# A change to a kernel

A Trainium2 kernel in raw Bass. Each change is traced through the code before it is run; then its result is given, and at the end why.

## The inputs

The reference program's inputs, by name, type and shape:

~~~text
x: float32 [64, 64, 1024]
itok_B_8_3872: int32 [64]
itok_B_0_7: int32 [64]
itok_B_0_2: int32 [64]
condB_codebook: float32 [64]
L0_cond_log_dt: float32 [64]
L0_cond_C: float32 [64, 64, 2]
L0_cond_log_A_real: float32 [64, 64]
L0_cond_A_imag: float32 [64, 64]
L0_cond_D: float32 [64]
L1_cond_W: float32 [1024, 1024]
L1_cond_Wr: float32 [8, 1024]
L1_cond_A: float32 [8, 16, 1024]
L1_cond_B: float32 [8, 1024, 16]
L2_cond_W: float32 [1024, 1024]
L2_cond_lora_A: float32 [5, 1024, 32]
L2_cond_lora_B_w: float32 [1024, 32]
L3_cond_weight: float32 [1024, 1024]
L3_cond_scale_log: float32 [1024, 8, 1]
L3_cond_lora_A: float32 [64, 1024]
L3_cond_lora_B: float32 [1024, 64]
~~~

## The kernel

This version passes the check below. Parts that the changes do not touch are left out, as marked.

~~~python
from contextlib import ExitStack
import math
import concourse.bass as bass
from concourse import mybir
F32 = mybir.dt.float32
F32R = mybir.dt.float32r
I32 = mybir.dt.int32
U32 = mybir.dt.uint32
ALU = mybir.AluOpType
ACT = mybir.ActivationFunctionType
AX_X = mybir.AxisListType.X
P = 128
BANK = 512
MAGIC = 12582912.0
LN2_HI, LN2_LO = 0.693145751953125, 1.42860682030941723e-6
TWO_PI = (6.28125, 0.0019350051879882812, 3.0199157663446e-07)
BIG = 3.0e38
def resid_stack_kernel(nc, x, lengths, languages, labels, codebook, log_dt, C_ri, log_A_real, A_imag, D_skip,
                       W1, Wr, A_lang, B_lang, W2, A_lab, B_lab, W3, scale_log, A3_lora, B3_lora, out):
    B, H, L = x.shape
    N = A_imag.shape[1]
    NC = L // P
    E, R, _ = A_lang.shape
    ER = E * R
    NL, _, RL = A_lab.shape
    LR = NL * RL
    R3 = A3_lora.shape[0]
    K_CODES = codebook.shape[0]
    HB = 2
    TILES = H // HB
    SPAN = 32
    LOWC = ER + E + LR
    C_H, C_LOG, C_LOW = L, L + ER, L + ER + E
    MW = L + LOWC
    EW = L + ER
    KP = 2 * P
    PARTS = P // SPAN
    MULT = SPAN + 2 * PARTS + 2
    assert (B, N, ER, LR, HB * B, L // SPAN) == (64, 64, 128, 160, P, SPAN)
    MT = EW // P
    kpad = nc.dram_tensor("kpad", [H, 2, KP], F32, kind="Internal").ap()
    cursor = [(nc.sbuf_base + 31) // 32 * 32]
    def place(name, shape, dt, at=None):
        off = cursor[0] if at is None else at
        size = 4 * math.prod(shape[1:])
        t = nc.alloc_sbuf_tensor_at(name, shape, dt, offset=off)
        cursor[0] = off + (size + 31) // 32 * 32
        return t
    QUARTERS = 4
    QO = L // QUARTERS
    QT_TILES = QO // P
    QCOLS = QT_TILES * L
    ident = place("ident", [P, P], F32)
    iota = place("iota", [P, K_CODES], F32)
    mask = place("mask", [P, NC, B], I32)
    langbias = place("langbias", [P, E], F32)
    labsel = place("labsel", [P, NL], F32)
# ... lines 58 to 74 left out
    Bw3 = place("Bw3", [P, NC, 3 * RL], F32)
    A3 = [place("A3a", [P, NC, QO], F32)]
    region_q = cursor[0]
    vq = place("vq", [P, QT_TILES, L], F32)
    dq = [place(f"dq{n}", [P, QT_TILES, L], F32) for n in range(2)]
    step_t = place("step_t", [P, 2, 1024], F32)
    qq = [place(f"quant{q}", [P, QT_TILES, L], F32) for q in range(QUARTERS)]
    tau = place("tau", [P, K_CODES + 1], F32)
    cb = place("cb", [P, K_CODES], F32)
# ... lines 84 to 88 left out
    half_pi = place("half_pi", [P, 1], F32)
    scale3 = place("scale3", [P, NC, NC], F32)
    inv_scale3 = place("inv_scale3", [P, NC, NC], F32)
    assert cursor[0] <= nc.sbuf_usable_end, cursor[0]
    E1 = place("E1", [P, NC, EW], F32, at=region_m)
    A2 = place("A2", [P, NC, L], F32)
# ... lines 95 to 97 left out
    A3hh = place("A3hh", [2 * R3, L], F32R)
    A3lo = place("A3lo", [2 * R3, L], F32R)
    assert cursor[0] <= region_carry, (cursor[0], region_carry)
# ... lines 101 to 107 stand in the diff
    C_U, C_W, C_CHUNK = slice(SPAN, SPAN + PARTS), slice(SPAN + PARTS, SPAN + 2 * PARTS), SPAN + 2 * PARTS
    theta = place("theta", [P, H, MULT], F32, at=region_q)
    turns = place("turns", [P, H, MULT], F32)
# ... lines 111 to 122 left out
    Vt = place("Vt", [P, H, SPAN], F32, at=region_q - 4 * NC * QO)
    nat = place("nat", [H, 16, N], F32, at=region_carry + 4 * 2 * EW)
    logs = place("logs", [H, 1 + N], F32)
# ... lines 126 to 133 stand in the diff
    len_i = place("len_i", [P, B], I32)
    len_f = place("len_f", [P, B], F32)
    ids_i = place("ids_i", [P, 2], I32)
    ids_f = place("ids_f", [P, 2], F32)
    lidx = place("lidx", [P, NC, B], F32)
    zpad = place("zpad", [H, 2, P], F32)
    cbw = place("cbw", [P, 4, K_CODES], F32)
    cbs = place("cbs", [P, 4], F32)
    codesT = place("codesT", [K_CODES, 3, P], F32)
    sel = place("sel", [K_CODES, K_CODES], F32)
    assert cursor[0] <= region_carry + 4 * NC * EW
    CB = NC * B
    SB = CB - B
# ... lines 147 to 150 left out
    QB = place("QB", [P, HB, PARTS, SPAN], F32, at=at_quant3)
# ... lines 152 to 167 left out
    SL_ROWS = NC // HB
# ... lines 169 to 178 left out
    assert cursor[0] <= region_lowrank + 4 * NC * QO, (cursor[0], region_lowrank)
    with ExitStack() as ctx:
        bank = [ctx.enter_context(nc.psum_tensor(f"bank{n}", [P, BANK], F32)) for n in range(8)]
# ... lines 182 to 188 stand in the diff
            sem("consts_ready"), sem("pool_step"), sem("bw_ready"), sem("e1_ready"), sem("a2_ready"))
        dve_step, act_step, stage_full, stage_free = sem("dve_step"), sem("act_step"), sem("stage_full"), sem("stage_free")
        places_ready, sel_ready, early_done = sem("places_ready"), sem("sel_ready"), sem("early_done")
        nat_rem, nat_sin, nat4_ready = sem("nat_rem"), sem("nat_sin"), sem("nat4_ready")
        tab_rem, tab_sin, tab_pow, tab_out = sem("tab_rem"), sem("tab_sin"), sem("tab_pow"), sem("tab_out")
        exp_ready, exp_done, cols_ready, a3_pad = sem("exp_ready"), sem("exp_done"), sem("cols_ready"), sem("a3_pad")
        kern_full, kern_taken, kernT_full = sem("kern_full"), sem("kern_taken"), sem("kernT_full")
        kf_ready, kh_ready, kl_ready = sem("kf_ready"), sem("kh_ready"), sem("kl_ready")
        b3_hi, b3_lo = sem("b3_hi"), sem("b3_lo")
        quant_init, quant_done, v_used = sem("quant_init"), sem("quant_done"), sem("v_used")
        qt_full, qt_free, a3_ready = sem("qt_full"), sem("qt_free"), sem("a3_ready")
        m_full, m_taken, m_lo, lowrank_hi, lowrank_lo = sem("m_full"), sem("m_taken"), sem("m_lo"), sem("lowrank_hi"), sem("lowrank_lo")
        passed = {e: sem(f"waits_passed_{e}") for e in ("dve", "pool")}
        def hold(eng, name):
# ... lines 203 to 225 stand in the diff
            return max([k + 1 for k in range(n) if m_bank(k) is m_bank(n)], default=0)
        def stage(j):
            return bank[jobno[j] % 2]
# ... lines 229 to 265 left out
        with nc.Block() as block:
            @block.sync
            def _(sp):
                def store(i):
                    for hh in range(HB):
                        sp.dma_start(bass.AP(out.tensor, (HB * i + hh) * L, [[H * L, B], [1, L]]),
                                     O[hh * B:(hh + 1) * B, :]).then_inc(out_stored, 16)
                def load_q(i):
                    sp.wait_ge(xq_done, HB * i)
                    load_x(i, X, x_loaded)
                def load_T(i):
                    sp.wait_ge(xT_done, HB * i)
                    load_x(i, XT, xt_loaded)
# ... lines 279 to 311 stand in the diff
                sp.wait_ge(consts_ready, 1)
                sp.dma_start(kpad[:, :, 0:P], zpad[:, :, :]).then_inc(kpad_stored, 16)
                sp.dma_start(Drow[:, :], D_skip.rearrange("(a h) -> a h", a=1)).then_inc(ld_d, 16)
                for it in range(NC):
                    sp.dma_start(LA[:, it, :, :], A_lab[:, it * P:(it + 1) * P, :].rearrange("l i r -> i l r")).then_inc(ld_la, 16)
                def next_w3(q):
                    for t in range(QT_TILES):
                        sp.wait_ge(v_used, QT_TILES * (q - 1) + t + 1)
# ... lines 320 to 354 left out
            def _(pool):
# ... lines 356 to 381 left out
                def c_lo(i):
                    pool.wait_ge(ch_done, i + 1)
                    pool.tensor_tensor(Cl[:, :, :].rearrange("p h (k m) -> p h k m", k=PARTS), QC[:, :, :, :],
                                       Ch[:, :, :].bitcast(F32).rearrange("p h (k m) -> p h k m", k=PARTS), ALU.subtract).then_inc(cl_done, 1)
                n_step = [0]
                def step(ins):
                    n_step[0] += 1
# ... lines 389 to 396 stand in the diff
                                                     (iota[:, :], [[1, K_CODES]], 0, 0), (lidx[:, :, :], [[P, NC], [0, B]], 0, 1)):
                    pool.iota(t, pattern=pattern, base=base, channel_multiplier=multiplier, allow_small_or_imprecise_dtypes=True)
# ... lines 399 to 431 stand in the diff
                        pool.wait_ge(lowrank_hi, 3)
                        pool.tensor_tensor(Ml[:, :, C_H:C_LOW], AT[:, :, :], Mh[:, :, C_H:C_LOW].bitcast(F32), ALU.subtract).then_inc(lowrank_lo, 1)
                        pool.tensor_tensor(Ml[:, :, C_LOW:MW], LAp[:, 0:NC, :], Mh[:, :, C_LOW:MW].bitcast(F32), ALU.subtract).then_inc(lowrank_lo, 1)
                        pool.tensor_tensor(BLl[:, :], LAp[:, NC, :], BLh[:, :].bitcast(F32), ALU.subtract).then_inc(lowrank_lo, 1)
                    elif name == "a3" and which[0] == which[1]:
                        q = which[0]
                        pool.wait_ge(stage_free, jobno[j] + 1)
# ... lines 439 to 441 left out
                    elif name == "m":
                        q, mt = which
                        n = mno[j]
                        pool.wait_ge(m_taken, n + 1)
                        rows, hi, lo = m_parts(q, mt)
                        if mt == MT:
                            rows = slice(2 * RL, 3 * RL)
                            lo = hi = hi[2 * RL:3 * RL, :]
                            pool.wait_ge(m_lo, n)
                            pool.wait_ge(a3_ready, QT_TILES * min(q + 2, QUARTERS))
# ... lines 452 to 459 stand in the diff
                            pool.wait_ge(qb_step, Q_STEPS)
                        elif j == ("m", LAST_Q, 4):
                            pool.wait_ge(tab_out, 1)
# ... lines 463 to 481 left out
            def _(pe):
# ... lines 483 to 576 left out
                def several(j, count, one):
                    if jobno[j] >= 2:
                        pe.wait_ge(stage_free, jobno[j] - 1)
# ... lines 580 to 590 stand in the diff
                        pe.wait_ge(b3_lo, 2)
                        pe.wait_ge(a3_pad, 1)
                    o = (q * QT_TILES + t) * P
# ... lines 594 to 596 left out
                def w2t(ot, half):
# ... lines 598 to 601 left out
                def codes_t():
# ... lines 603 to 605 left out
                def codes():
# ... lines 607 to 609 left out
                def nat4_t():
                    pe.wait_ge(nat4_ready, 1)
                    several(("nat4",), 4, lambda ps, n: pe.transpose(ps[:, n * H:(n + 1) * H], nat4[:, n, :], ident[0:H, 0:H]))
                def at(g):
                    if g == 0:
                        pe.wait_ge(ld_rank, 48)
                    several(("at", g), 4, lambda ps, n: pe.transpose(
# ... lines 617 to 632 stand in the diff
                                             start=(it == 0), stop=(it == NC - 1))
                    last.then_inc(qt_full, 1)
                def lap(mt):
                    if mt == 0:
                        pe.wait_ge(ld_la, 16 * NC)
                    several(("lap", mt), NC, lambda ps, it: pe.matmul(
                        ps[:, 0:LR], E1[:, it, mt * P:(mt + 1) * P], LA[:, it, :, :].rearrange("p l r -> p (l r)"),
                        start=(it == 0), stop=(it == NC - 1)))
                def a3(q, n):
                    if n == 0:
# ... lines 643 to 655 stand in the diff
                        last = pe.transpose(bank[3][0:H, k * SPAN:(k + 1) * SPAN], Kt[:, k, :], ident[0:SPAN, 0:SPAN])
                    last.then_inc(kernT_full, 1)
                def m(q, mt):
                    n = mno[("m", q, mt)]
                    if mt == 0:
                        pe.wait_ge(stage_free, jobno[("a3", q, 3)] + 1)
                        pe.wait_ge(a3_ready, QT_TILES * (q + 1))
                        if q == 0:
                            pe.wait_ge(qt_free, NC)
                            pe.wait_ge(bw_ready, 3)
                    if m_before(n):
                        pe.wait_ge(m_taken, m_before(n))
# ... lines 668 to 676 stand in the diff
                    do[name](*which)
                    if j == ("m", LAST_Q, 4):
                        state_transpose(0, first=True)
# ... lines 680 to 686 stand in the diff
                    elif j == ("m", LAST_Q, 8):
                        for hh in range(HB):
                            within(0, hh, first=True)
# ... lines 690 to 703 left out
            def _(act):
# ... lines 705 to 785 left out
                def step(ins):
                    n_step[0] += 1
                    ins.then_inc(act_step, 1)
                    act.wait_ge(act_step, n_step[0])
                def take(j, out, in_, scale=1.0):
                    act.wait_ge(stage_full, jobno[j] + 1)
                    act.activation(out, in_, ACT.Copy, scale=scale).then_inc(stage_free, 1)
                def sines(k):
                    act.wait_ge(tab_rem, k + 1)
                    rows = slice(k * HH, (k + 1) * HH)
# ... lines 796 to 802 left out
                def state_columns():
# ... lines 804 to 808 left out
                    for hh, rows in enumerate((lo_n, hi_n)):
                        for n, (t, scale) in enumerate(((pow_r, 1.0), (pow_i, 1.0), (pow_i, -1.0))):
                            last = act.activation(coef[rows, :, :, n], t[rows, hh:H:HB, C_CHUNK:MULT], ACT.Copy, scale=scale)
                    last.then_inc(cols_ready, 1)
                def kernel_rows():
# ... lines 814 to 819 stand in the diff
                    step(act.activation(nat[:, 4, :], nat[:, 3, :], ACT.Sin, scale=0.5))
                    step(act.activation(nat[:, 5, :], nat[:, 3, :], ACT.Abs))
                    act.activation(nat[:, 6, :], nat[:, 5, :], ACT.Sin, bias=half_pi[0:H, 0:1], scale=-0.5).then_inc(nat_sin, 1)
                def init_quarter(q):
# ... lines 824 to 849 stand in the diff
                        take(j, tabs[:, :, :], stage(j)[:, 0:4 * H].rearrange("p (q h) -> p q h", q=4))
                    elif name == "at":
                        g = which[0]
# ... lines 853 to 855 left out
                    elif name == "qt":
                        kt = which[0]
                        if kt == 2:
                            act.wait_ge(bw_ready, 3)
                            act.wait_ge(kpad_stored, 16)
                            act.wait_ge(early_done, 1)
                        s = 2 + 3 * (kt % 2)
                        act.wait_ge(qt_full, kt + 1)
                        act.activation(QT[:, kt, 0:BANK], bank[s][:, :], ACT.Copy)
                        act.activation(QT[:, kt, BANK:L], bank[s + 1][:, :], ACT.Copy)
# ... lines 866 to 871 stand in the diff
                        if mt == MT - 1:
                            act.wait_ge(stage_free, jobno[j] + 1)
                            act.activation(Mh[:, :, C_H:C_LOW], AT[:, :, :], ACT.Copy).then_inc(lowrank_hi, 1)
                            act.activation(Mh[:, :, C_LOW:MW], LAp[:, 0:NC, :], ACT.Copy).then_inc(lowrank_hi, 1)
                            act.activation(BLh[:, :], LAp[:, NC, :], ACT.Copy).then_inc(lowrank_hi, 1)
# ... lines 877 to 881 left out
                    else:
                        q, mt = which
                        n = mno[j]
                        rows, hi, _ = m_parts(q, mt)
# ... lines 886 to 932 left out
            def _(dve):
# ... lines 934 to 989 left out
                GATE_STEPS, GATE_EARLY = 10, 4
                def gate(i, part):
                    done = [(0, GATE_EARLY)[part]]
                    def step(ins):
                        done[0] += 1
                        ins.then_inc(gate_step, 1)
                        dve.wait_ge(gate_step, GATE_STEPS * i + done[0])
# ... lines 997 to 1074 left out
                def step(ins):
                    n_step[0] += 1
                    ins.then_inc(dve_step, 1)
                    dve.wait_ge(dve_step, n_step[0])
                def exp_to(dst, src, rows, w):
                    t = [ex[0:rows, n, 0:w] for n in range(6)]
                    bits = ex_bits[0:rows, 0:w]
                    step(dve.tensor_scalar(t[0], src, -87.0, 88.0, ALU.max, ALU.min))
                    step(dve.tensor_scalar(t[1], t[0], 1.0 / math.log(2.0), MAGIC, ALU.mult, ALU.add))
                    step(dve.tensor_scalar(t[2], t[1], MAGIC, None, ALU.subtract))
                    step(dve.scalar_tensor_tensor(t[3], t[2], -LN2_HI, t[0], ALU.mult, ALU.add))
                    step(dve.scalar_tensor_tensor(t[4], t[2], -LN2_LO, t[3], ALU.mult, ALU.add))
                    step(dve.tensor_scalar(t[5], t[4], 1.0 / math.factorial(7), None, ALU.mult))
                    for n in range(6, 0, -1):
                        step(dve.scalar_tensor_tensor(t[5], t[5], 1.0 / math.factorial(n), t[4], ALU.add, ALU.mult))
                    step(dve.tensor_scalar(t[5], t[5], 1.0, None, ALU.add))
                    step(dve.tensor_scalar(bits, t[2], 127.0, float(1 << 23), ALU.add, ALU.mult))
                    step(dve.tensor_tensor(dst, t[5], bits.bitcast(F32), ALU.mult))
                def reduce_angle(dst, ang, tmp):
                    step(dve.tensor_scalar(tmp, ang, 1.0 / (2 * math.pi), MAGIC, ALU.mult, ALU.add))
                    step(dve.tensor_scalar(tmp, tmp, MAGIC, None, ALU.subtract))
# ... lines 1096 to 1102 stand in the diff
                step(dve.tensor_scalar(cbs[:, 0:1], cbs[:, 1:2], 1e-8, None, ALU.max))
                step(dve.reciprocal(cbs[:, 1:2], cbs[:, 0:1]))
                step(dve.tensor_scalar(cb[:, :], cb[:, :], cbs[:, 1:2], None, ALU.mult))
                step(dve.tensor_tensor(tau[:, 1:K_CODES], cb[:, 0:K_CODES - 1], cb[:, 1:K_CODES], ALU.add))
# ... lines 1107 to 1125 left out
                step(dve.tensor_copy(n_steps[:, :], a[0:1, K_CODES - 1:K_CODES]))
                dve.tensor_scalar(places, places, 1.0, None, ALU.subtract).then_inc(places_ready, 1)
                for n, (lo_part, raw, hi_part) in enumerate(((B3s[R3:2 * R3, :], B3raw[R3:2 * R3, :], B3s[R3:2 * R3, :]),
# ... lines 1129 to 1148 stand in the diff
                step(dve.scalar_tensor_tensor(nat[:, 9, :], nat[:, 9, :], 1.0, mag, ALU.add, ALU.mult))
                step(dve.tensor_scalar(nat[:, 9, :], nat[:, 9, :], 1.0, None, ALU.subtract))
                step(dve.scalar_tensor_tensor(nat[:, 10, :], sh, 2.0, ch, ALU.mult, ALU.mult))
# ... lines 1152 to 1175 left out
                for s in range(2):
                    cols = slice(s * N, (s + 1) * N)
                    step(dve.tensor_copy(nat4[:, 0, cols], dtA_re))
                    last = dve.tensor_copy(nat4[:, 1, cols], dtA_im)
# ... lines 1180 to 1191 stand in the diff
                step(dve.tensor_copy(held[:, 0:1], cb[:, 0:1]))
                step(dve.tensor_copy(held[:, 1:K_CODES], kept_code[:, 0:K_CODES - 1]))
                step(dve.tensor_tensor(kept_code, kept_code, held, ALU.subtract))
                rise = kept_code
                n_kept = dve.value_load(n_steps[0:1, 0:1], min_val=0, max_val=K_CODES - 1)
                CH = step_t.shape[2]
# ... lines 1198 to 1209 stand in the diff
                        cols = slice(c * CH, (c + 1) * CH)
                        dve.wait_ge(dve_step, at + c + 1)
                        dve.tensor_tensor(qf[:, cols], qf[:, cols], step_t[:, c, :], ALU.add).then_inc(dve_step, 1)
                per = 2 * n_ch
                groups = QT_TILES * NC
                for q in range(QUARTERS):
                    tiles = slice(q * QT_TILES, (q + 1) * QT_TILES)
                    vf, df, qf = (t[:, :, :].rearrange("p t k -> p (t k)") for t in (vq, dq[q % 2], qq[q]))
                    vg, qg = (t[:, :, :].rearrange("p t (g k) -> p (t g) k", g=NC) for t in (vq, qq[q]))
                    inv_g, scale_g = (t[:, tiles, :].rearrange("p t g -> p (t g)").unsqueeze(2).broadcast_to([P, groups, P])
# ... lines 1220 to 1227 left out
                    done = base
                    for bit in reversed(range(BITS)):
                        worth = 1 << bit
# ... lines 1231 to 1243 stand in the diff
                        done += per * worth
                    n_step[0] = base + per * (K_CODES - 1)
# ... lines 1246 to 1256 stand in the diff
                    rows = slice(half * HH, (half + 1) * HH)
                    tb = [P, HH, MULT]
                    step(dve.tensor_tensor(theta[:, rows, :], tabs[:, 1, rows].unsqueeze(2).broadcast_to(tb),
                                           mrow[:, :].unsqueeze(1).broadcast_to(tb), ALU.mult))
                    reduce_angle(rem[:, rows, :], theta[:, rows, :], turns[:, rows, :]).then_inc(tab_rem, 1)
# ... lines 1262 to 1266 left out
                for half in range(2):
                    rows = slice(half * HH, (half + 1) * HH)
# ... lines 1269 to 1274 left out
                    last = dve.tensor_tensor(pow_i[:, rows, :], theta[:, rows, :], mag, ALU.mult)
# ... lines 1276 to 1343 left out
    shape = inputs["x"].shape
# ... lines 1345 to 1348 left out
~~~

## The check

Each version is built for the chip and then run in the instruction-level simulator with its race detector on. The run must end, and the outputs must be finite and agree with the reference within bounds. A version can fail by a data race, a semaphore race, a deadlock, NaN or inf, wrong values, a read of memory that it has not written, or a refusal by the build. The simulator fills memory that was never written with NaN and refuses most reads of bytes that still belong to an earlier tile.

## Change 1, to the kernel above

~~~diff
--- before.py
+++ after.py
@@ -101,7 +101,8 @@
     A3.append(place("A3b", [P, NC, QO], F32, at=region_lowrank))
     m32 = place("m32", [P, 2, QO], F32)
     assert cursor[0] <= after_lowrank
-    B3n = place("B3n", [P, NC, 2, R3], F32, at=region_q + 4 * (5 * QCOLS + 2 * 1024))
+    scale8 = place("scale8", [NC, P * NC], F32, at=region_q + 4 * (4 * QCOLS + 2 * 1024))
+    B3n = place("B3n", [P, NC, R3], F32, at=region_q + 4 * (5 * QCOLS + 2 * 1024))
     B3raw = place("B3raw", [2 * R3, L], F32, at=region_q + 4 * (6 * QCOLS + 2 * 1024))
     A3raw = place("A3raw", [2 * R3, L], F32)
     HH = H // 2
@@ -126,8 +127,10 @@
     exps = place("exps", [H, 1 + N], F32)
     c_in = place("c_in", [H, N, 2], F32)
     nat4 = place("nat4", [H, 4, 2 * N], F32)
-    ex = place("ex", [P, 6, H + 1], F32)
-    ex_bits = place("ex_bits", [P, H + 1], I32)
+    ex = place("ex", [P, 6, H], F32)
+    ex_bits = place("ex_bits", [P, H], I32)
+    nx = place("nx", [H, 7, 1 + N], F32)
+    nx_bits = place("nx_bits", [H, 1 + N], I32)
     A_nat = place("A_nat", [P, L], F32)
     Wr_nat = place("Wr_nat", [E, L], F32)
     BwIn = place("BwIn", [P, NC, RL], F32)
@@ -182,7 +185,8 @@
         def sem(name):
             return ctx.enter_context(nc.semaphore(name))
         ld_kgen, ld_codes, ld_ids, ld_d = sem("ld_kgen"), sem("ld_codes"), sem("ld_ids"), sem("ld_d")
-        ld_b3, ld_rank, ld_w1, ld_blang, ld_la = sem("ld_b3"), sem("ld_rank"), sem("ld_w1"), sem("ld_blang"), sem("ld_la")
+        ld_b3, ld_a3, ld_rank, ld_blang, ld_la = sem("ld_b3"), sem("ld_a3"), sem("ld_rank"), sem("ld_blang"), sem("ld_la")
+        ld_w1, ld_scale = [sem(f"ld_w1_block{it}") for it in range(NC)], sem("ld_scale")
         ld_w2, ld_w3 = [sem("ld_w2a"), sem("ld_w2b")], [sem(f"ld_w3_tile{t}") for t in range(QT_TILES)]
         kpad_stored = sem("kpad_stored")
         consts_ready, pool_step, bw_ready, e1_ready, a2_ready = (
@@ -203,23 +207,25 @@
             eng.sem_inc(passed[name], 1)
         def deltas(q):
             return [("delta", q, n) for n in range(2 * QT_TILES)]
-        order = [("b3t", 0), ("b3t", 1), ("codesT",)] + deltas(0) + [("w2t", 0, 0), ("w2t", 0, 1)]
-        between = {0: [("codes",)], 1: [("nat4",), ("at", 0), ("at", 1), ("wrt",)], 2: deltas(1), 5: deltas(2), NC - 1: deltas(3)}
+        order = [("scale",), ("b3t", 0), ("b3t", 1), ("w2t", 0, 0), ("w2t", 0, 1), ("qt0", 0), ("codesT",)] + deltas(0)
+        order += [("qt0", 1), ("codes",)]
+        between = {1: [("nat4",), ("at", 0), ("at", 1), ("wrt",)] + deltas(1)[:2], 2: deltas(1)[2:], 5: deltas(2)[:2], 6: deltas(2)[2:]}
         for kt in range(NC):
             if kt + 1 < NC:
                 order += [("w2t", kt + 1, 0), ("w2t", kt + 1, 1)]
             order += [("qt", kt)] + between.get(kt, [])
-        order += [("a3", 0, n) for n in range(4)] + [("lap", mt) for mt in range(MT)]
+        order += deltas(3)[:2] + [("a3", 0, n) for n in range(4)] + [("lap", mt) for mt in range(MT)] + deltas(3)[2:]
         for q in range(QUARTERS):
             for mt in range(MT + 1):
                 order += [("m", q, mt)]
-                if q + 1 < QUARTERS and mt in (2, 4, 6, 8):
-                    order += [("a3", q + 1, mt // 2 - 1)]
-        jobs = [j for j in order if j[0] not in ("qt", "m")]
+                if q + 1 < QUARTERS and mt in (3, 5, 7, 8):
+                    order += [("a3", q + 1, (3, 5, 7, 8).index(mt))]
+        jobs = [j for j in order if j[0] not in ("qt0", "qt", "m")]
         jobno = {j: n for n, j in enumerate(jobs)}
         mno = {j: n for n, j in enumerate(j for j in order if j[0] == "m")}
         LAST_Q = QUARTERS - 1
         M_LAST = mno["m", LAST_Q, 0]
+        KERN_IN = 6
         def m_bank(n):
             return bank[2 + n % 6 if n < M_LAST else 4 + n % 4]
         def m_before(n):
@@ -279,33 +285,31 @@
                 def load_within(i):
                     sp.wait_ge(t0_done, HB * i)
                     load_toep(i)
-                for n in range(2):
-                    sp.dma_start(B3n[:, :, n, :], B3_lora.rearrange("(t p) r -> p t r", p=P)).then_inc(ld_b3, 16)
-                    sp.dma_start(A3raw[n * R3:(n + 1) * R3, :], A3_lora).then_inc(ld_b3, 16)
-                sp.dma_start(cb[:, :], bass.AP(codebook.tensor, 0, [[0, P], [1, K_CODES]])).then_inc(ld_codes, 16)
-                sp.dma_start(scale3[:, :, :], scale_log.rearrange("(t p) g a -> p t (g a)", p=P)).then_inc(ld_codes, 16)
-                sp.dma_start(logs[:, 0:1], log_dt.rearrange("(h a) -> h a", a=1)).then_inc(ld_kgen, 16)
-                sp.dma_start(logs[:, 1:1 + N], log_A_real).then_inc(ld_kgen, 16)
-                sp.dma_start(nat[:, 0, :], A_imag).then_inc(ld_kgen, 16)
-                sp.dma_start(c_in[:, :, :], C_ri).then_inc(ld_kgen, 16)
-                for ot in range(NC):
-                    sp.dma_start(E1[:, ot, 0:L], W1[ot * P:(ot + 1) * P, :]).then_inc(ld_w1, 16)
                 def load_w2(ot):
                     sp.dma_start(W2s[:, ot % 2, :], W2[ot * P:(ot + 1) * P, :]).then_inc(ld_w2[ot % 2], 16)
                 def load_w3(q, t):
                     sp.dma_start(vq[:, t, :], W3[q * QO + t * P:q * QO + (t + 1) * P, :]).then_inc(ld_w3[t], 16)
+                sp.dma_start(cb[:, :], bass.AP(codebook.tensor, 0, [[0, P], [1, K_CODES]])).then_inc(ld_codes, 16)
+                sp.dma_start(logs[:, 0:1], log_dt.rearrange("(h a) -> h a", a=1)).then_inc(ld_kgen, 16)
+                sp.dma_start(logs[:, 1:1 + N], log_A_real).then_inc(ld_kgen, 16)
+                sp.dma_start(nat[:, 0, :], A_imag).then_inc(ld_kgen, 16)
+                sp.dma_start(B3n[:, :, :], B3_lora.rearrange("(p t) r -> p t r", t=NC)).then_inc(ld_b3, 16)
+                sp.dma_start(scale8[:, :], scale_log.rearrange("(t p) g a -> t (p g a)", p=P)).then_inc(ld_scale, 16)
+                for n in range(2):
+                    sp.dma_start(A3raw[n * R3:(n + 1) * R3, :], A3_lora).then_inc(ld_a3, 16)
                 load_w2(0)
+                sp.dma_start(c_in[:, :, :], C_ri).then_inc(ld_kgen, 16)
+                sp.dma_start(len_i[:, :], bass.AP(lengths.tensor, 0, [[0, P], [1, B]])).then_inc(ld_ids, 16)
+                for hh in range(HB):
+                    rows = slice(hh * B, (hh + 1) * B)
+                    sp.dma_start(ids_i[rows, 0:1], languages.rearrange("(b a) -> b a", a=1)).then_inc(ld_ids, 16)
+                    sp.dma_start(ids_i[rows, 1:2], labels.rearrange("(b a) -> b a", a=1)).then_inc(ld_ids, 16)
                 load_w2(1)
                 for it in range(NC):
                     sp.dma_start(E1[:, it, L:EW].rearrange("p (e r) -> p e r", e=E),
                                  B_lang[:, it * P:(it + 1) * P, :].rearrange("e o r -> o e r")).then_inc(ld_blang, 16)
                 for t in range(QT_TILES):
                     load_w3(0, t)
-                sp.dma_start(len_i[:, :], bass.AP(lengths.tensor, 0, [[0, P], [1, B]])).then_inc(ld_ids, 16)
-                for hh in range(HB):
-                    rows = slice(hh * B, (hh + 1) * B)
-                    sp.dma_start(ids_i[rows, 0:1], languages.rearrange("(b a) -> b a", a=1)).then_inc(ld_ids, 16)
-                    sp.dma_start(ids_i[rows, 1:2], labels.rearrange("(b a) -> b a", a=1)).then_inc(ld_ids, 16)
                 sp.dma_start(A_nat[:, :], A_lang.rearrange("e r d -> (e r) d")).then_inc(ld_rank, 16)
                 sp.dma_start(Wr_nat[:, :], Wr).then_inc(ld_rank, 16)
                 sp.dma_start(BwIn[:, :, :], B_lab.rearrange("(t p) r -> p t r", p=P)).then_inc(ld_rank, 16)
@@ -389,8 +393,10 @@
                     ins.then_inc(pool_step, 1)
                     pool.wait_ge(pool_step, n_step[0])
                 step(pool.memset(ident[:, :], 0.0))
-                pool.memset(half_pi[:, :], math.pi / 2)
-                pool.memset(zpad[:, :, :], 0.0)
+                step(pool.memset(half_pi[:, :], math.pi / 2))
+                step(pool.memset(zpad[:, :, :], 0.0))
+                pool.memset(A3lo[R3:, :].bitcast(F32), 0.0).then_inc(a3_pad, 1)
+                pool.wait_ge(a3_pad, 1)
                 for t, pattern, base, multiplier in ((mrow[:, 0:SPAN], [[1, SPAN]], 0, 0), (mrow[:, C_U], [[SPAN, PARTS]], 0, 0),
                                                      (mrow[:, C_W], [[-SPAN, PARTS]], P - SPAN + 1, 0),
                                                      (mrow[:, C_CHUNK:MULT], [[P, 2]], P, 0),
@@ -399,33 +405,68 @@
                 pool.affine_select(out=ident[:, :], in_=ident[:, :], compare_op=ALU.not_equal, fill=1.0, base=0,
                                    pattern=[[-1, P]], channel_multiplier=1).then_inc(consts_ready, 1)
                 pool.wait_ge(consts_ready, 1)
-                def finish_quarter(q):
-                    for t in range(QT_TILES):
-                        pool.wait_ge(v_used, QT_TILES * q + t + 1)
-                        rounded = qq[q][:, t, :].rearrange("p (g k) -> p g k", g=NC)
-                        step(pool.tensor_tensor(rounded, rounded, scale3[:, q * QT_TILES + t, :].unsqueeze(2).broadcast_to([P, NC, P]), ALU.mult))
-                    pool.tensor_tensor(qq[q][:, :, :], qq[q][:, :, :], dq[q % 2][:, :, :], ALU.add).then_inc(quant_done, 1)
-                pool.wait_ge(ld_b3, 64)
-                pool.tensor_tensor(A3lo[R3:, :], A3raw[R3:, :], A3raw[R3:, :], ALU.subtract).then_inc(a3_pad, 1)
-                pool.wait_ge(a3_pad, 1)
-                pool.wait_ge(ld_w1, 16 * NC)
-                for it in range(NC):
+                def madd(out, a, scale, b):
+                    w = out.shape[1]
+                    step(pool.tensor_scalar(nx[:, 6, 0:w], a, scale, None, ALU.mult))
+                    step(pool.tensor_tensor(out, nx[:, 6, 0:w], b, ALU.add))
+                def e1_diagonal(it):
+                    pool.wait_ge(ld_w1[it], 16)
                     d = E1[:, it, it * P:(it + 1) * P]
                     pool.tensor_tensor(d, d, ident[:, :], ALU.add).then_inc(e1_ready, 1)
-                for it in range(NC):
+                def a2_diagonal(it):
                     pool.wait_ge(stage_free, jobno[("w2t", it, it // 4)] + 1)
                     d = A2[:, it, it * P:(it + 1) * P]
                     pool.tensor_tensor(d, d, ident[:, :], ALU.add).then_inc(a2_ready, 1)
-                    if it == 0:
-                        pool.wait_ge(ld_blang, 16 * NC)
-                        pool.tensor_scalar(E1[:, :, L:EW], E1[:, :, L:EW], 2.0, None, ALU.mult).then_inc(e1_ready, 1)
-                    if it == 1:
-                        pool.wait_ge(ld_rank, 48)
-                        for n in range(3):
-                            pool.tensor_scalar(Bw3[:, :, n * RL:(n + 1) * RL], BwIn[:, :, :], 0.5, None, ALU.mult).then_inc(bw_ready, 1)
-                    if it == NC - 3:
-                        finish_quarter(0)
-                finish_quarter(1)
+                t = [nx[:, n, :] for n in range(6)]
+                def poly(n):
+                    step(pool.tensor_scalar(t[5], t[5], 1.0 / math.factorial(n), None, ALU.add))
+                    step(pool.tensor_tensor(t[5], t[5], t[4], ALU.mult))
+                pool.wait_ge(ld_kgen, 48)
+                step(pool.tensor_scalar(t[0], logs[:, :], -87.0, 88.0, ALU.max, ALU.min))
+                step(pool.tensor_scalar(t[1], t[0], 1.0 / math.log(2.0), MAGIC, ALU.mult, ALU.add))
+                step(pool.tensor_scalar(t[2], t[1], MAGIC, None, ALU.subtract))
+                madd(t[3], t[2], -LN2_HI, t[0])
+                madd(t[4], t[2], -LN2_LO, t[3])
+                e1_diagonal(0)
+                pool.wait_ge(e1_ready, 1)
+                step(pool.tensor_scalar(t[5], t[4], 1.0 / math.factorial(7), None, ALU.mult))
+                for n in (6, 5, 4):
+                    poly(n)
+                e1_diagonal(1)
+                a2_diagonal(0)
+                e1_diagonal(2)
+                pool.wait_ge(e1_ready, 3)
+                pool.wait_ge(a2_ready, 1)
+                for n in (3, 2, 1):
+                    poly(n)
+                e1_diagonal(3)
+                pool.wait_ge(e1_ready, 4)
+                step(pool.tensor_scalar(t[5], t[5], 1.0, None, ALU.add))
+                step(pool.tensor_scalar(nx_bits[:, :], t[2], 127.0, float(1 << 23), ALU.add, ALU.mult))
+                step(pool.tensor_tensor(exps[:, :], t[5], nx_bits[:, :].bitcast(F32), ALU.mult))
+                dt, dtA_re, dtA_im, rem_n, turn_n = exps[:, 0:1], nat[:, 1, :], nat[:, 2, :], nat[:, 3, :], nat[:, 7, :]
+                step(pool.tensor_scalar(dtA_re, exps[:, 1:1 + N], dt, -1.0, ALU.mult, ALU.mult))
+                step(pool.tensor_scalar(dtA_im, nat[:, 0, :], dt, None, ALU.mult))
+                e1_diagonal(4)
+                e1_diagonal(5)
+                pool.wait_ge(e1_ready, 6)
+                step(pool.tensor_scalar(turn_n, dtA_im, 1.0 / (2 * math.pi), MAGIC, ALU.mult, ALU.add))
+                step(pool.tensor_scalar(turn_n, turn_n, MAGIC, None, ALU.subtract))
+                madd(rem_n, turn_n, -TWO_PI[0], dtA_im)
+                madd(rem_n, turn_n, -TWO_PI[1], rem_n)
+                step(pool.tensor_scalar(turn_n, turn_n, -TWO_PI[2], None, ALU.mult))
+                pool.tensor_tensor(rem_n, rem_n, turn_n, ALU.add).then_inc(nat_rem, 1)
+                pool.wait_ge(nat_rem, 1)
+                e1_diagonal(6)
+                e1_diagonal(7)
+                a2_diagonal(1)
+                pool.wait_ge(ld_blang, 16 * NC)
+                pool.tensor_scalar(E1[:, :, L:EW], E1[:, :, L:EW], 2.0, None, ALU.mult).then_inc(e1_ready, 1)
+                pool.wait_ge(ld_rank, 48)
+                for n in range(3):
+                    pool.tensor_scalar(Bw3[:, :, n * RL:(n + 1) * RL], BwIn[:, :, :], 0.5, None, ALU.mult).then_inc(bw_ready, 1)
+                for it in range(2, NC):
+                    a2_diagonal(it)
                 for j in order:
                     name, *which = j
                     if j == ("lap", MT - 1):
@@ -452,8 +493,6 @@
                         pool.tensor_tensor(lo, m32[rows, n % 2, :], hi.bitcast(F32), ALU.subtract).then_inc(m_lo, 1)
                         if mt == MT:
                             pool.wait_ge(m_lo, n + 1)
-                        if j == ("m", 0, 4):
-                            finish_quarter(2)
                         if j == ("m", LAST_Q, 2):
                             pool.wait_ge(cols_ready, 1)
                             expand_b(0, first=True)
@@ -580,11 +619,14 @@
                     for n in range(count):
                         last = one(stage(j), n)
                     last.then_inc(stage_full, 1)
+                def scale_t():
+                    pe.wait_ge(ld_scale, 16)
+                    several(("scale",), NC, lambda ps, g: pe.transpose(ps[:, g * NC:(g + 1) * NC], scale8[:, g::NC], ident[0:NC, 0:NC]))
                 def b3t(g):
                     if g == 0:
-                        pe.wait_ge(ld_b3, 64)
+                        pe.wait_ge(ld_b3, 16)
                     several(("b3t", g), 4, lambda ps, n: pe.transpose(
-                        ps[0:2 * R3, n * P:(n + 1) * P], B3n[:, 4 * g + n, :, :].rearrange("p n r -> p (n r)"), ident[:, :]))
+                        ps[0:R3, n * P:(n + 1) * P], B3n[:, 4 * g + n, :], ident[:, :]))
                 def delta(q, n):
                     t, half = n // 2, n % 2
                     if q == 0 and n == 0:
@@ -617,16 +659,24 @@
                         ps[:, n * P:(n + 1) * P], A_nat[:, (4 * g + n) * P:(4 * g + n + 1) * P], ident[:, :]))
                 def wrt():
                     several(("wrt",), NC, lambda ps, c: pe.transpose(ps[:, c * E:(c + 1) * E], Wr_nat[:, c * P:(c + 1) * P], ident[0:E, 0:E]))
+                def qt0(part):
+                    if part == 0:
+                        pe.wait_ge(a2_ready, 1)
+                        pe.wait_ge(stage_free, jobno[("w2t", 0, 1)] + 1)
+                    for it in range(part * NC // 2, (part + 1) * NC // 2):
+                        pe.wait_ge(e1_ready, it + 1)
+                        for n in range(2):
+                            pe.matmul(bank[2 + n][:, :], A2[:, it, 0:P], E1[:, it, n * BANK:(n + 1) * BANK], start=(it == 0), stop=(it == NC - 1))
                 def qt(kt):
-                    if kt == 0:
-                        pe.wait_ge(e1_ready, NC)
                     pe.wait_ge(a2_ready, kt + 1)
                     pe.wait_ge(stage_free, jobno[("w2t", kt, 1)] + 1)
                     if kt >= 2:
                         pe.wait_ge(qt_free, kt - 1)
                     s = 2 + 3 * (kt % 2)
                     for n, (a, b) in enumerate(((0, BANK), (BANK, L), (L, EW))):
-                        if kt == 0 and a == L:
+                        if kt == 0 and a < L:
+                            continue
+                        if kt == 0:
                             pe.wait_ge(e1_ready, NC + 1)
                         for it in range(NC):
                             last = pe.matmul(bank[s + n][:, 0:b - a], A2[:, it, kt * P:(kt + 1) * P], E1[:, it, a:b],
@@ -643,13 +693,15 @@
                         pe.wait_ge(quant_done, q + 1)
                     several(("a3", q, n), 2 * QT_TILES, lambda ps, m: pe.transpose(
                         ps[:, m * P:(m + 1) * P], qq[q][:, m % QT_TILES, (2 * n + m // QT_TILES) * P:(2 * n + m // QT_TILES + 1) * P], ident[:, :]))
-                def kern():
-                    pe.wait_ge(cols_ready, 2)
-                    pe.wait_ge(tab_out, 1)
-                    pe.wait_ge(m_taken, M_LAST)
-                    for h in range(H):
+                def kern(part):
+                    if part == 0:
+                        pe.wait_ge(cols_ready, 2)
+                        pe.wait_ge(tab_out, 1)
+                        pe.wait_ge(m_taken, M_LAST)
+                    for h in range(part * H // 4, (part + 1) * H // 4):
                         last = pe.matmul(bank[2][0:SPAN, PARTS * h:PARTS * (h + 1)], Vt[:, h, :], X1T[:, h, 0:PARTS], start=True, stop=True)
-                    last.then_inc(kern_full, 1)
+                    if part == 3:
+                        last.then_inc(kern_full, 1)
                 def kern_transpose():
                     pe.wait_ge(kf_ready, 1)
                     for k in range(PARTS):
@@ -668,9 +720,11 @@
                     rows = 3 * RL if mt == MT else P
                     for kt in range(NC):
                         lhs = Bw3[:, kt, :] if mt == MT else QT[:, kt, mt * P:(mt + 1) * P]
+                        if (q, mt) == (LAST_Q, KERN_IN) and kt < 4:
+                            kern(kt)
                         last = pe.matmul(m_bank(n)[0:rows, 0:QO], lhs, A3[q % 2][:, kt, :], start=(kt == 0), stop=(kt == NC - 1))
                     last.then_inc(m_full, 1)
-                do = dict(b3t=b3t, delta=delta, w2t=w2t, codesT=codes_t, codes=codes, nat4=nat4_t, at=at, wrt=wrt, qt=qt, lap=lap,
+                do = dict(scale=scale_t, b3t=b3t, delta=delta, w2t=w2t, codesT=codes_t, codes=codes, nat4=nat4_t, at=at, wrt=wrt, qt0=qt0, qt=qt, lap=lap,
                           a3=a3, m=m)
                 for j in order:
                     name, *which = j
@@ -680,7 +734,6 @@
                     elif j == ("m", LAST_Q, 5):
                         for hh in range(HB):
                             chunk_states(0, hh, first=True)
-                        kern()
                     elif j == ("m", LAST_Q, 6):
                         kern_transpose()
                         state_transpose(1)
@@ -814,6 +867,8 @@
                     act.activation(Vt[lo_n, :, :], pow_r[lo_n, :, 0:SPAN], ACT.Copy)
                     act.activation(Vt[hi_n, :, :], pow_i[hi_n, :, 0:SPAN], ACT.Copy).then_inc(cols_ready, 1)
                 lo_n, hi_n = slice(0, N), slice(N, 2 * N)
+                for it in range(NC):
+                    act.dma_start(E1[:, it, 0:L], W1[it * P:(it + 1) * P, :]).then_inc(ld_w1[it], 16)
                 def nat_sine():
                     act.wait_ge(nat_rem, 1)
                     act.wait_ge(consts_ready, 1)
@@ -824,26 +879,33 @@
                     act.activation(qq[q][:, :, :].rearrange("p t k -> p (t k)"), cb[:, 0:1].to_broadcast([P, QCOLS]), ACT.Copy).then_inc(quant_init, 1)
                 for j in order:
                     name, *which = j
-                    if name == "b3t":
-                        take(j, B3raw[:, which[0] * BANK:(which[0] + 1) * BANK], stage(j)[0:2 * R3, :], scale=0.5)
+                    if name == "scale":
+                        take(j, scale3[:, :, :].rearrange("p t g -> p g t"), stage(j)[:, 0:NC * NC].rearrange("p (g t) -> p g t", t=NC))
+                    elif name == "b3t":
+                        blocks = slice(4 * which[0], 4 * which[0] + 4)
+                        act.wait_ge(stage_full, jobno[j] + 1)
+                        for rows in (slice(0, R3), slice(R3, 2 * R3)):
+                            last = act.activation(B3raw[rows, :].rearrange("r (p t) -> r t p", t=NC)[:, blocks, :],
+                                                  stage(j)[0:R3, :].rearrange("r (t p) -> r t p", t=4), ACT.Copy, scale=0.5)
+                        last.then_inc(stage_free, 1)
                         if which[0] == 1:
                             act.wait_ge(stage_free, jobno[j] + 1)
                             act.activation(B3s[:, :], B3raw[:, :], ACT.Copy).then_inc(b3_hi, 1)
-                            act.wait_ge(ld_b3, 64)
+                            act.wait_ge(ld_a3, 32)
                             act.activation(A3hh[:, :], A3raw[:, :], ACT.Copy).then_inc(b3_hi, 1)
                     elif name == "delta":
                         q, n = which
                         if n == 0 and q >= 2:
                             act.wait_ge(quant_done, q - 1)
                         take(j, dq[q % 2][:, n // 2, n % 2 * BANK:(n % 2 + 1) * BANK], stage(j)[:, :])
+                        if (q, n) == (0, 2 * QT_TILES - 1):
+                            nat_sine()
+                            init_quarter(0)
                     elif name == "w2t":
                         ot, half = which
                         take(j, A2[:, 4 * half:4 * half + 4, ot * P:(ot + 1) * P], stage(j)[:, :].rearrange("p (t k) -> p t k", t=4))
-                        if j == ("w2t", 1, 1):
-                            nat_sine()
                     elif name == "codesT":
                         take(j, codesT[:, :, :], stage(j)[0:K_CODES, 0:3 * P].rearrange("p (n k) -> p n k", n=3))
-                        init_quarter(0)
                     elif name == "codes":
                         take(j, steps[:, :, :], stage(j)[:, 0:2 * K_CODES].rearrange("p (n k) -> p n k", n=2))
                     elif name == "nat4":
@@ -866,6 +928,8 @@
                         act.activation(QT[:, kt, L:EW], bank[s + 2][:, 0:ER], ACT.Copy).then_inc(qt_free, 1)
                         if kt in (3, 4, 6):
                             init_quarter((3, 4, 6).index(kt) + 1)
+                    elif name == "qt0":
+                        pass
                     elif name == "lap":
                         mt = which[0]
                         take(j, LAp[:, mt, :], stage(j)[:, 0:LR])
@@ -1096,7 +1160,7 @@
                     step(dve.scalar_tensor_tensor(dst, tmp, -TWO_PI[0], ang, ALU.mult, ALU.add))
                     step(dve.scalar_tensor_tensor(dst, tmp, -TWO_PI[1], dst, ALU.mult, ALU.add))
                     return dve.scalar_tensor_tensor(dst, tmp, -TWO_PI[2], dst, ALU.mult, ALU.add)
-                dve.wait_ge(ld_codes, 32)
+                dve.wait_ge(ld_codes, 16)
                 w0, w1, w2, places = (cbw[:, k, :] for k in range(4))
                 step(dve.scalar_tensor_tensor(w0, cb[:, :], -1.0, cb[:, :], ALU.mult, ALU.max))
                 step(dve.reduce_max(cbs[:, 1:2], w0, AX_X))
@@ -1129,20 +1193,23 @@
                                                              (A3lo[0:R3, :], A3raw[0:R3, :], A3hh[0:R3, :]))):
                     dve.wait_ge(b3_hi, n + 1)
                     dve.tensor_tensor(lo_part, raw, hi_part.bitcast(F32), ALU.subtract).then_inc(b3_lo, 1)
+                dve.wait_ge(stage_free, jobno[("scale",)] + 1)
                 flat = scale3[:, :, :].rearrange("p t g -> p (t g)")
                 exp_to(flat, flat, P, NC * NC)
                 step(dve.reciprocal(inv_scale3[:, :, :], scale3[:, :, :]))
-                dve.wait_ge(ld_kgen, 64)
-                exp_to(exps[:, :], logs[:, :], H, 1 + N)
-                dt, eA, Aim = exps[:, 0:1], exps[:, 1:1 + N], nat[:, 0, :]
-                step(dve.tensor_scalar(nat[:, 1, :], eA, dt, -1.0, ALU.mult, ALU.mult))
-                step(dve.tensor_scalar(nat[:, 2, :], Aim, dt, None, ALU.mult))
-                dtA_re, dtA_im = nat[:, 1, :], nat[:, 2, :]
-                reduce_angle(nat[:, 3, :], dtA_im, nat[:, 7, :]).then_inc(nat_rem, 1)
-                exp_to(nat[:, 8, :], dtA_re, H, N)
+                dve.wait_ge(ld_ids, 80)
+                step(dve.tensor_copy(len_f[:, :], len_i[:, :]))
+                step(dve.tensor_tensor(mask[:, :, :], lidx[:, :, :], len_f[:, :].unsqueeze(1).broadcast_to([P, NC, B]), ALU.is_lt))
+                step(dve.tensor_copy(ids_f[:, :], ids_i[:, :]))
+                step(dve.tensor_scalar(langbias[:, :], iota[:, 0:E], ids_f[:, 0:1], 5.0, ALU.is_equal, ALU.mult))
+                dve.tensor_scalar(labsel[:, :], iota[:, 0:NL], ids_f[:, 1:2], None, ALU.is_equal).then_inc(early_done, 1)
                 dve.wait_ge(stage_free, jobno[("codesT",)] + 1)
                 dve.wait_ge(consts_ready, 1)
                 dve.tensor_scalar(sel[:, :], iota[0:K_CODES, :], codesT[:, 0, 0:1], None, ALU.is_equal).then_inc(sel_ready, 1)
+                dve.wait_ge(ld_kgen, 64)
+                dve.wait_ge(nat_rem, 1)
+                eA, Aim, dtA_re, dtA_im = exps[:, 1:1 + N], nat[:, 0, :], nat[:, 1, :], nat[:, 2, :]
+                exp_to(nat[:, 8, :], dtA_re, H, N)
                 dve.wait_ge(nat_sin, 1)
                 sh, ch, mag = nat[:, 4, :], nat[:, 6, :], nat[:, 8, :]
                 step(dve.scalar_tensor_tensor(nat[:, 9, :], sh, -2.0, sh, ALU.mult, ALU.mult))
@@ -1180,12 +1247,6 @@
                     if s == 0:
                         step(last)
                 last.then_inc(nat4_ready, 1)
-                dve.wait_ge(ld_ids, 80)
-                step(dve.tensor_copy(len_f[:, :], len_i[:, :]))
-                step(dve.tensor_tensor(mask[:, :, :], lidx[:, :, :], len_f[:, :].unsqueeze(1).broadcast_to([P, NC, B]), ALU.is_lt))
-                step(dve.tensor_copy(ids_f[:, :], ids_i[:, :]))
-                step(dve.tensor_scalar(langbias[:, :], iota[:, 0:E], ids_f[:, 0:1], 5.0, ALU.is_equal, ALU.mult))
-                dve.tensor_scalar(labsel[:, :], iota[:, 0:NL], ids_f[:, 1:2], None, ALU.is_equal).then_inc(early_done, 1)
                 dve.wait_ge(stage_free, jobno[("codes",)] + 1)
                 kept_tau, kept_code = steps[:, 0, :], steps[:, 1, :]
                 held = step_t[:, 0, 0:K_CODES]
@@ -1198,12 +1259,11 @@
                 n_ch = QCOLS // CH
                 BITS = K_CODES.bit_length() - 1
                 assert K_CODES == 1 << BITS
-                def rise_from(k, at, vf, qf, first):
+                def rise_from(k, at, vf, qf):
                     k = nc.s_assert_within(k, 0, K_CODES - 1, skip_runtime_bounds_check_because="k is below n_kept")
                     assert n_ch == 2
                     for c in range(n_ch):
-                        if not first:
-                            dve.wait_ge(dve_step, at - 1 + c)
+                        dve.wait_ge(dve_step, at - 1 + c)
                         dve.tensor_scalar(step_t[:, c, :], vf[:, c * CH:(c + 1) * CH], kept_tau[:, bass.ds(k, 1)], rise[:, bass.ds(k, 1)],
                                           ALU.is_gt, ALU.mult).then_inc(dve_step, 1)
                     for c in range(n_ch):
@@ -1231,13 +1291,12 @@
                         with dve.If((n_kept & worth) > 0):
                             first = (n_kept >> (bit + 1)) << (bit + 1)
                             if worth == 1:
-                                rise_from(first, done, vf, qf, True)
-                                dve.wait_ge(dve_step, done + per)
+                                rise_from(first, done, vf, qf)
                             else:
                                 with dve.Fori(0, worth // 2) as pair:
                                     for u in range(2):
-                                        rise_from(first + 2 * pair + u, done + (2 * pair + u) * per, vf, qf, u == 0)
-                                    dve.wait_ge(dve_step, done + (2 * pair + 2) * per)
+                                        rise_from(first + 2 * pair + u, done + (2 * pair + u) * per, vf, qf)
+                            dve.wait_ge(dve_step, done + per * worth)
                             hold(dve, "dve")
                         with dve.Else():
                             dve.sem_inc(dve_step, per * worth)
@@ -1246,11 +1305,9 @@
                     for t in range(QT_TILES):
                         step(dve.tensor_tensor(qq[q][:, t, :], qq[q][:, t, :], vq[:, t, :], ALU.subtract))
                         dve.tensor_tensor(qq[q][:, t, :], qq[q][:, t, :], vq[:, t, :], ALU.add).then_inc(v_used, 1)
-                    if q == QUARTERS - 1:
-                        dve.wait_ge(v_used, QT_TILES * QUARTERS)
-                        step(dve.tensor_tensor(qg, qg, scale_g, ALU.mult))
-                        dve.wait_ge(quant_done, QUARTERS - 1)
-                        dve.tensor_tensor(qf, qf, df, ALU.add).then_inc(quant_done, 1)
+                    dve.wait_ge(v_used, QT_TILES * (q + 1))
+                    step(dve.tensor_tensor(qg, qg, scale_g, ALU.mult))
+                    dve.tensor_tensor(qf, qf, df, ALU.add).then_inc(quant_done, 1)
                 dve.wait_ge(quant_done, QUARTERS)
                 dve.wait_ge(stage_full, jobno[("a3", 1, 3)] + 1)
                 def angles(half):
~~~

### Trace

1. Hunks in order.
 - Allocation: `scale8` is new at word 4*QCOLS+2048 of region_q. `B3n` loses its doubled axis. `ex` narrows and `nx`, `nx_bits` are new.
 - Semaphores: `ld_a3` and `ld_scale` are new, and `ld_w1` becomes eight semaphores.
 - Order: jobs `scale` and `qt0` are new, and the deltas and `a3` slots move. `KERN_IN` = 6.
 - SP: loads are reordered, and `c_in` now follows `load_w2(0)`. W1 moves to the ACT queue.
 - Pool: memset of `A3lo`, the exp and angle on `nx`, interleaved diagonals; `finish_quarter` goes.
 - PE: `scale_t`, a narrower `b3t`, `qt0` on banks 2 and 3, and `kern` in four parts.
 - ACT: `scale` take, strided `B3raw`, moved `nat_sine` and `init_quarter(0)`.
 - DVE: `ld_codes` 16, early ids block, `rise_from` waits, and finishing in every quarter.

2. Sizes: L = 1024, NC = 8, QO = 256, QT_TILES = 2, QCOLS = 2048. `quant0` begins at word 3*2048+2048, so `scale8` is in quant1, `B3n` in quant2, and `B3raw` with `A3raw` fill quant3. Does ACT's `init_quarter(1)` at kt = 3 overwrite unread `scale8`? ACT's own `scale` take waited `stage_full` long before that. `B3n` is covered likewise by the b3t `stage_full` waits. For quant3, PE's delta waits `b3_lo` 2 and ACT takes the deltas before kt = 6. Pool's read of `A3raw` is gone. No overlap is exposed.

3. Scale layout. `scale8[:, g::NC]` is [8,128], with element p*8+g for row t; its transpose is [128,8] at columns g*8. The take writes `"p t g -> p g t"`, so g = 0, 3 and 7 land properly. For B3, row p*8+t is at partition p, block t; ACT writes `"r (p t) -> r t p"` and restores column p*8+t. `b3t` has four blocks of 128 columns in a 512-column bank. Values agree.

4. Identity and iota. `scale_t` shows only `pe.wait_ge(ld_scale, 16)`; PE's opening lines are left out, and the previous first job `b3t` likewise showed only its load wait. The moved DVE block reads `lidx` and `iota` ahead of its printed `consts_ready` wait. It does follow `stage_free` of `scale`, whose transpose consumes `ident`. Whether PE's prelude waits `consts_ready` is not printed, so nothing is concluded against it.

5. `early_done` moves ahead of DVE's `nat` work. Could ACT's QT write at kt = 2 overwrite nat? The assert `cursor[0] <= region_carry + 4 * NC * EW` and nat's offset suggest that sharing. Between qt 1 and qt 2 stands `("nat4",)`; PE waits `nat4_ready`, which follows the DVE nat steps, and ACT takes that job before kt = 2. `bw_ready` 3 covers BwIn and `kpad_stored` covers zpad. The job order closes this.

6. Pool's new head. `pool.wait_ge(ld_kgen, 48)` precedes reads of `logs`, and later of `nat[:, 0, :]`. Who increments `ld_kgen`? Four SP DMAs do: `logs[:, 0:1]`, `logs[:, 1:1 + N]`, `nat[:, 0, :]` and `c_in`, 16 each, 64 in all. Between the third and the fourth, SP issues B3n, scale8, two A3raw loads and `load_w2(0)`, with no printed wait among them. Thus `c_in` can be in flight with the first three. A value of 48 can be the three needed loads, or two of them plus `c_in`, or 16+16+8+8 from partial engine increments. The Trainium skill's DMA page says completion is not FIFO per issuing engine, and that two DMAs in flight sharing a semaphore can let an earlier threshold pass before the earlier transfer has landed. Before the change the only printed wait on it was 64, the full total.

7. Is there another edge that brings pool behind the three loads? Its earlier waits are `pool_step`, `a3_pad` and `consts_ready`, all its own. `logs` is read in the very next instruction. `nat[:, 0, :]` is read after the exp; the later waits on `ld_w1`, `stage_free` and `e1_ready` order W1 and W2 only. Nothing separates the increments of `c_in` from the wait of 48.

8. Other load counts: `ld_codes` has 16 in total, `ld_b3` 16, `ld_a3` 32 for a wait of 32, `ld_ids` 80 for 80, `ld_scale` 16, each `ld_w1[it]` 16. All are waited in full. Beside these, `ld_kgen` at 48 is partial.

9. Pool arithmetic. `madd` uses scratch 6 with each step waited. `t[5]` takes n = 6..1, then +1, and is multiplied by the bits. `e1_ready` reaches 8 after the diagonals and 9 after the doubling; PE waits `it + 1`, then NC+1 = 9. Increments and uses match.

10. Deadlock. `qt0(0)` needs `e1_ready` 4, `a2_ready` 1 and the w2t takes; pool reaches `e1_diagonal(3)` after only loads and the first w2t take. ACT's `nat_sine` waits `nat_rem`, which pool sets before needing w2t(1). DVE sets `sel_ready` ahead of waiting `nat_sin`. PE's qt 0 tail needs `e1_ready` 9, behind `a2_diagonal(1)`, whose w2t(1) job precedes it. No cycle appears in the printed lines.

11. Banks. `qt0` fills 2 and 3, and qt 0 skips them and uses 4; qt 1 uses 5 to 7. `kern` writes bank 2 within m(3,6), where n = 33 gives bank 4+1 = 5. It waits `m_taken` 27 first. Disjoint.

12. DVE finish. `rise_from` at base waits at-1 and at, already reached; a later trip waits on the previous adds for each half. After the loop it waits `done + per * worth`, before `hold`. Each quarter waits `v_used` 2, 4, 6, 8, scales, then adds; `quant_done` runs 1 to 4 on DVE alone. deltas(2) waits 1 and deltas(3) waits 2, both attainable from earlier deltas. The delta waits in 1220-1227 are left out.

13. The early-met fault is pool's partial wait: different DMA increments can satisfy 48, and the bytes behind it may then be unlanded, which is also a data race in consequence. It arises at the first `ld_kgen` wait on any schedule with `c_in` unordered. If the detector instead treats one queue's completions as ordered, no other printed fault remains. The forecast is a semaphore race.

Verdict before the run: it fails with a semaphore race (chance of passing: 31 in 100).

### Result

The version failed with a semaphore race.

~~~text
SemaphoreRace: SP (I-166) increments semaphore 100:ld_kgen from 48 to 64 and is not ordered after Pool (I-1078)'s wait for it >= 48, which can be met by SP (I-158) (incremented it to 16), SP (I-159) (incremented it to 32), SP (I-160) (incremented it to 48) and also by SP (I-159) (incremented it to 32), SP (I-160) (incremented it to 48) and this update: on hardware the wait may pass after either.
~~~

## Trying a fix

Steps 6 and 7 found it. SP's I-158, I-159 and I-160 are the `logs` and `nat` loads that should meet Pool's I-1078 wait for `ld_kgen` >= 48; I-166 is `c_in`, which can replace I-158. A repair must keep `c_in` out of that count. Its own semaphore does so without delaying Pool, and DVE's printed wait for 64 must move with it.

~~~diff
--- before.py
+++ after.py
@@ -186,4 +186,5 @@
             return ctx.enter_context(nc.semaphore(name))
         ld_kgen, ld_codes, ld_ids, ld_d = sem("ld_kgen"), sem("ld_codes"), sem("ld_ids"), sem("ld_d")
+        ld_cin = sem("ld_cin")
         ld_b3, ld_a3, ld_rank, ld_blang, ld_la = sem("ld_b3"), sem("ld_a3"), sem("ld_rank"), sem("ld_blang"), sem("ld_la")
         ld_w1, ld_scale = [sem(f"ld_w1_block{it}") for it in range(NC)], sem("ld_scale")
@@ -299,5 +300,5 @@
                     sp.dma_start(A3raw[n * R3:(n + 1) * R3, :], A3_lora).then_inc(ld_a3, 16)
                 load_w2(0)
-                sp.dma_start(c_in[:, :, :], C_ri).then_inc(ld_kgen, 16)
+                sp.dma_start(c_in[:, :, :], C_ri).then_inc(ld_cin, 16)
                 sp.dma_start(len_i[:, :], bass.AP(lengths.tensor, 0, [[0, P], [1, B]])).then_inc(ld_ids, 16)
                 for hh in range(HB):
@@ -1207,5 +1208,5 @@
                 dve.wait_ge(consts_ready, 1)
                 dve.tensor_scalar(sel[:, :], iota[0:K_CODES, :], codesT[:, 0, 0:1], None, ALU.is_equal).then_inc(sel_ready, 1)
-                dve.wait_ge(ld_kgen, 64)
+                dve.wait_ge(ld_cin, 16)
                 dve.wait_ge(nat_rem, 1)
                 eA, Aim, dtA_re, dtA_im = exps[:, 1:1 + N], nat[:, 0, :], nat[:, 1, :], nat[:, 2, :]
~~~

`ld_kgen` now totals 48, so Pool's wait needs all three loads. DVE waits for all of `ld_cin` and gets the other loads through `nat_rem`. One more semaphore is used, and a left-out wait for `ld_kgen` 64 would deadlock. The larger risk is a fault that the first hid: `deltas(3)[2:]` now follow the last `lap`, where `Mh` is written, and the placing of `Mh` is left out. A pass is still the likelier outcome. Chance of passing: 70 in 100.

The patched version passed the check.

The pass bears out that the partial count was the only fault that the check finds, and that the forecast's worry over `deltas(3)[2:]` and `Mh`, a guess at left-out lines, did not come true under the check; the patched version was not run on a chip. The patch cures the fault for one more semaphore. Pool still need not wait for `c_in`, and no printed line needs the same mending. The try's "must" is too strict: a Pool wait for all 64 would also remove the race, but it would hold Pool back for a load that it does not read.

## Why change 1 failed

The kernel before the change printed only the full wait, `dve.wait_ge(ld_kgen, 64)`, so all four loads had landed before DVE read any of them.

The rule is in the message ("on hardware the wait may pass after either") and in the Trainium skill's page on DMA: completion is not FIFO per issuing engine, and two DMAs in flight that share a semaphore can let an early threshold pass. A run on a chip can go wrong: Pool could read `logs[:, 0:1]` unlanded. Not run on a chip.

The trace in hindsight. The trace's forecast was right, by the true cause. Steps 6 and 7 decided it.

Step 11 is false in "n = 33 gives bank 4+1 = 5" and "`m_taken` 27". MT is (1024+128)/128 = 9, so each quarter has 10 m jobs; m(3,6) is n = 36, bank 4+0 = 4, and `M_LAST` is 30. Bank 2 remains separate from bank 4, so that conclusion stands.

Step 7 is inexact in "order W1 and W2 only": the `stage_free` wait in `a2_diagonal(0)` also follows ACT's takes of `scale` and `b3t` and its wait for `ld_a3`, so it covers those loads too. That wait comes after Pool's wait of 48 and its read of `logs`, so the conclusion stands.

Step 4 left PE's prelude open and step 5 guessed where QT lies; neither is printed. Step 13's doubt about queue order is settled by the message. The trace named no second fault, and the patched version showed none; the data race of step 13 is a consequence that went with the partial count.

To carry over. When a wait asks for only part of what in-flight DMAs add to one semaphore, list every incrementer: any other that is ordered neither after the wait nor after the increments that it counts can fill the count. Give that load its own semaphore, order its increment, or wait for the full total.
